# A change to a kernel

A Trainium2 kernel in Tile for eight cores. Each change is traced through the code before it is run; then its result is given, and at the end why.

## The reference

~~~python
import numpy as np
import jax
import jax.numpy as jnp
def _softmax(x, axis=-1):
    return jax.nn.softmax(x, axis=axis)
def _gelu(x):
    return jax.nn.gelu(x, approximate=True)
def _silu(x):
    return jax.nn.silu(x)
def _sigmoid(x):
    return jax.nn.sigmoid(x)
def _layernorm(x, axis=-1, eps=1e-05):
    m = jnp.mean(x, axis=axis, keepdims=True)
    v = jnp.var(x, axis=axis, keepdims=True)
    return (x - m) / jnp.sqrt(v + eps)
def _scatter_add(tgt, idx, src, axis=0):
    return tgt.at[idx].add(src)
def _segment_sum(src, seg, n):
    return jax.ops.segment_sum(src, seg, n)
kernel_name = 'mk_seq_preln_d1_jaxref_r2_18dd4c'
def setup_float32(seed: int=0):
    np.random.seed(seed)
    _w = jnp.asarray
    def _L0_attn_setup():
        import jax, jax.numpy as jnp
        import numpy as np
        N_HEADS = 16
        WINDOW = 128
        def _sliding_window_bias(seq_len: int) -> jnp.ndarray:
            i = jnp.arange(seq_len)[:, None]
            j = jnp.arange(seq_len)[None, :]
            allowed = jnp.abs(i - j) <= WINDOW
            return jnp.where(allowed, 0.0, -jnp.inf).astype(jnp.float32)
        key = jax.random.key(0)
        ks = jax.random.split(key, 6)
        B, S, D = (2, 1024, 512)
        std = 0.02
        x = jax.random.normal(ks[0], (B, S, D), dtype=jnp.float32)
        wq = jax.random.normal(ks[1], (D, D), dtype=jnp.float32) * std
        wk = jax.random.normal(ks[2], (D, D), dtype=jnp.float32) * std
        wv = jax.random.normal(ks[3], (D, D), dtype=jnp.float32) * std
        wo = jax.random.normal(ks[4], (D, D), dtype=jnp.float32) * std
        bq = jnp.zeros((D,), jnp.float32)
        bk = jnp.zeros((D,), jnp.float32)
        bv = jnp.zeros((D,), jnp.float32)
        bo = jnp.zeros((D,), jnp.float32)
        return {'x': x, 'wq': wq, 'bq': bq, 'wk': wk, 'bk': bk, 'wv': wv, 'bv': bv, 'wo': wo, 'bo': bo}
    _L0_attn_in = _L0_attn_setup()
    def _L0_ffn_setup():
        import jax, jax.numpy as jnp
        import numpy as np
        IN_FEATURES = 512
        OUT_FEATURES = 512
        B, S = (8, 2048)
        key = jax.random.key(0)
        kx, kw = jax.random.split(key)
        x = jax.random.normal(kx, (B, S, IN_FEATURES), dtype=jnp.float32)
        weight = jax.random.normal(kw, (OUT_FEATURES, IN_FEATURES), dtype=jnp.float32) * 0.1
        bias = jnp.zeros((OUT_FEATURES,), dtype=jnp.float32)
        return {'x': x, 'weight': weight, 'bias': bias}
    _L0_ffn_in = _L0_ffn_setup()
    _d = {'L0_attn_x': _L0_attn_in['x'], 'L0_attn_wq': _L0_attn_in['wq'], 'L0_attn_bq': _L0_attn_in['bq'], 'L0_attn_wk': _L0_attn_in['wk'], 'L0_attn_bk': _L0_attn_in['bk'], 'L0_attn_wv': _L0_attn_in['wv'], 'L0_attn_bv': _L0_attn_in['bv'], 'L0_attn_wo': _L0_attn_in['wo'], 'L0_attn_bo': _L0_attn_in['bo'], 'L0_ffn_weight': _L0_ffn_in['weight'], 'L0_ffn_bias': _L0_ffn_in['bias']}
    _x0 = _d['L0_attn_x']
    _d['L0_attn_x'] = jax.random.normal(jax.random.fold_in(jax.random.key(0), 1), (4, 2048, 512), dtype=_x0.dtype)
    del _x0
    return _d
def reference_float32(L0_attn_x, L0_attn_wq, L0_attn_bq, L0_attn_wk, L0_attn_bk, L0_attn_wv, L0_attn_bv, L0_attn_wo, L0_attn_bo, L0_ffn_weight, L0_ffn_bias):
    def _L0_attn_ref(x, wq, bq, wk, bk, wv, bv, wo, bo):
        import jax, jax.numpy as jnp
        import numpy as np
        N_HEADS = 16
        WINDOW = 128
        def _sliding_window_bias(seq_len: int) -> jnp.ndarray:
            i = jnp.arange(seq_len)[:, None]
            j = jnp.arange(seq_len)[None, :]
            allowed = jnp.abs(i - j) <= WINDOW
            return jnp.where(allowed, 0.0, -jnp.inf).astype(jnp.float32)
        B, S, D = x.shape
        H = N_HEADS
        dh = D // H
        scale = dh ** (-0.5)
        q = (x @ wq.T + bq).reshape(B, S, H, dh).transpose(0, 2, 1, 3)
        k = (x @ wk.T + bk).reshape(B, S, H, dh).transpose(0, 2, 1, 3)
        v = (x @ wv.T + bv).reshape(B, S, H, dh).transpose(0, 2, 1, 3)
        scores = jnp.einsum('bhqd,bhkd->bhqk', q, k) * scale
        scores = scores + _sliding_window_bias(S)[None, None]
        attn = jax.nn.softmax(scores, axis=-1)
        out = jnp.einsum('bhqk,bhkd->bhqd', attn, v)
        out = out.transpose(0, 2, 1, 3).reshape(B, S, D)
        return out @ wo.T + bo
    def _L0_ffn_ref(x, weight, bias):
        import jax, jax.numpy as jnp
        import numpy as np
        IN_FEATURES = 512
        OUT_FEATURES = 512
        B, S = (8, 2048)
        w_scale = jnp.mean(jnp.abs(weight))
        q_weight = jnp.sign(weight) * (jnp.abs(weight) > 0.5 * w_scale).astype(weight.dtype)
        i_scale = jnp.max(jnp.abs(x)) / 127.0
        q_input = jnp.clip(jnp.round(x / i_scale), -128.0, 127.0)
        out = jnp.einsum('bsk,ok->bso', q_input, q_weight) * w_scale * i_scale
        out = out + bias
        return out
    x = L0_attn_x
    x = x + _L0_attn_ref(_layernorm(x, axis=-1), L0_attn_wq, L0_attn_bq, L0_attn_wk, L0_attn_bk, L0_attn_wv, L0_attn_bv, L0_attn_wo, L0_attn_bo)
    x = x + _L0_ffn_ref(_layernorm(x, axis=-1), L0_ffn_weight, L0_ffn_bias)
    return x
_drawn_inputs = setup_float32
def setup_float32(seed=0):
    import zlib
    import numpy as np
    out = dict(_drawn_inputs(seed))
    spreads = {'L0_attn_bq': (0.0, 0.8),
     'L0_attn_bk': (0.0, 0.8),
     'L0_attn_bv': (0.0, 0.1),
     'L0_attn_bo': (0.0, 0.1),
     'L0_ffn_bias': (0.0, 0.1)}
    factors = {'L0_attn_wq': 7.621, 'L0_attn_wk': 7.45, 'L0_attn_wv': 3.438}
    for name, (base, spread) in spreads.items():
        noise = np.random.default_rng([zlib.crc32(name.encode()), seed]).standard_normal(out[name].shape)
        drawn = base * np.exp(spread * noise) if base else spread * noise
        out[name] = jnp.asarray(drawn.astype(out[name].dtype))
    for name, factor in factors.items():
        out[name] = (out[name] * factor).astype(out[name].dtype)
    return out
def setup_inputs():
    return {k: jnp.asarray(v).astype(jnp.bfloat16) for k, v in setup_float32(0).items()}
def reference(**inputs):
    out = reference_float32(**{k: v.astype(jnp.float32) for k, v in inputs.items()})
    return jax.tree.map(lambda v: v.astype(jnp.bfloat16), out)
~~~

## The kernel

This version passes the check below.

~~~python
from concourse import bass, mybir
from concourse.libnrt import (
    PhysicalAddress,
    get_dma_mask_from_physical,
    logical_to_physical_core_id,
)
ET = mybir.EngineType
AF = mybir.ActivationFunctionType
OP = mybir.AluOpType
AX = mybir.AxisListType
BF = mybir.dt.bfloat16
F16 = mybir.dt.float16
F32 = mybir.dt.float32
NB = 8
NK = 9
H = 16
SCALE = 32 ** -0.5
GAMMA = 0.5 * 3.63 * 32 ** 0.5
R_MIN, R_MAX = 1e-36, 1e32
MAGIC = 1536.0
GROUP = [list(range(8))]
def input_shard_spec():
    return {"L0_attn_x": (("core_a", "core_b"), None, None)}
def row_view(ap_1d, n=128):
    return ap_1d.unsqueeze(0).partition_broadcast(n) if ap_1d.ndim == 1 else ap_1d
def kernel(tc, ins, outs):
    nc = tc.nc
    out = outs[0]
    x = ins["L0_attn_x"]
    with (
        tc.sbuf_pool(name="cst", bufs=1) as cst,
        tc.sbuf_pool(name="wk", bufs=2) as wk,
        tc.psum_pool(name="ps", bufs=1) as ps,
    ):
        ha = nc.scalar.partition_id() % 2
        hs = nc.sync.partition_id() % 2
        xt = cst.tile([128, NK, 512], BF, name="xt")
        def load_x(i, eng):
            off = (ha if eng is nc.scalar else hs) * (1920 - 256 * i) + 128 * i
            eng.dma_start(out=xt[:, i, :], in_=x[0, bass.ds(off, 128), :])
        wT = {}
        def load_w(n, eng):
            wT[n] = cst.tile([128, 4, 512], BF, name="T" + n)
            eng.dma_start_transpose(out=wT[n][:], in_=ins[n][:, :])
        brow = cst.tile([1, 2, 512], BF, name="brow")
        bv = cst.tile([128, 512], BF, name="bv")
        bo = cst.tile([128, 512], BF, name="bo")
        fb = cst.tile([128, 512], BF, name="fb")
        nc.gpsimd.dma_start(out=brow[:, 0, :], in_=ins["L0_attn_bq"][:].unsqueeze(0))
        nc.gpsimd.dma_start(out=brow[:, 1, :], in_=ins["L0_attn_bk"][:].unsqueeze(0))
        ones = cst.tile([128, 128], BF, name="ones")
        nc.gpsimd.memset(ones[:], 1.0)
        ident = cst.tile([128, 128], BF, name="ident")
        nc.gpsimd.affine_select(out=ident[:], in_=ones[:], pattern=[[-1, 128]], compare_op=OP.is_equal, fill=0.0, base=0, channel_multiplier=1)
        still = cst.tile([128, 512], BF, name="still")
        nc.vector.memset(still[:], 0.0)
        cb = cst.tile([128, 2], F32, name="cb")
        nc.vector.memset(cb[:, 0:1], 1e-5)
        nc.vector.memset(cb[:, 1:2], 1e-12)
        magic = cst.tile([128, 1], F32, name="magic")
        nc.vector.memset(magic[:], MAGIC)
        AB = cst.tile([128, 3, 128], BF, name="AB")
        for k, s in enumerate((1, -1, 1)):
            nc.gpsimd.affine_select(out=AB[:, k, :], in_=ones[:], pattern=[[-s, 128]], compare_op=OP.is_ge, fill=0.0, base=0, channel_multiplier=s)
        BD = cst.tile([128, 4, 4, 32], BF, name="BD")
        SEL = cst.tile([128, 4, 128], BF, name="SEL")
        nc.vector.memset(BD[:], 0.0)
        for g in range(4):
            for j in range(4):
                nc.gpsimd.memset(BD[32 * j:32 * j + 32, g, j, g:g + 1], 1.0)
        selc = cst.tile([128, 4], BF, name="selc")
        msk = cst.tile([128, 2, 128], BF, name="msk")
        gh = nc.gpsimd.partition_id() % 2
        nc.gpsimd.tensor_copy(msk[:], AB[:, bass.ds(gh, 2), :])
        nc.gpsimd.dma_start(out=bv[:], in_=ins["L0_attn_bv"][:].partition_broadcast(128))
        nc.gpsimd.dma_start(out=bo[:], in_=ins["L0_attn_bo"][:].partition_broadcast(128))
        nc.gpsimd.dma_start(out=fb[:], in_=ins["L0_ffn_bias"][:].partition_broadcast(128))
        bcol = cst.tile([128, 8], F32, name="bcol")
        xnT = cst.tile([128, NK, 4, 128], BF, name="xnT")
        QT = cst.tile([128, NB, 4, 128], BF, name="QT")
        KT = cst.tile([128, NK, 4, 128], BF, name="KT")
        V1 = cst.tile([128, NK, H, 33], BF, name="V1")
        nc.gpsimd.memset(V1[:, :, :, 32:33], 1.0)
        CT = cst.tile([128, NB, 128], BF, name="CT")
        R = cst.tile([128, NB, H], F32, name="R")
        x1 = cst.tile([128, NB, 512], F32, name="x1")
        zb = cst.tile([128, NB, 512], BF, name="zb")
        zm = cst.tile([128, NB + 1], F32, name="zm")
        safe = cst.tile([128, NB, H], F32, name="safe")
        cr = cst.tile([128, 512], F32, name="cr")
        bvc = cst.tile([128, 4], BF, name="bvc")
        tr = cst.tile([128, 4, 512], F16, name="tr")
        rsum = cst.tile([128, 512], F16, name="rsum")
        o12 = cst.tile([128, 128], F16, name="o12")
        onesf = cst.tile([128, 128], F32, name="onesf")
        identf = cst.tile([128, 128], F32, name="identf")
        wsc = cst.tile([128, 3], F32, name="wsc")
        def mm_tile():
            return ps.tile([128, 512], F32, name="mm", bufs=2)
        def bias_columns():
            p = ps.tile([128, 8], F32, name="pv", bufs=2)
            for t in range(2):
                for c in range(4):
                    nc.tensor.matmul(p[:, 4 * t + c:4 * t + c + 1], lhsT=brow[:, t, 128 * c:128 * c + 128], rhs=ones[0:1, 0:1], start=True, stop=True)
            nc.vector.tensor_copy(bcol[:], p[:, 0:8])
        mvs = {}
        def stats(key, src):
            st = wk.tile([128, 6], F32, name=key[0] + "st", bufs=4)
            nc.vector.bn_stats(st[:], src)
            mv = wk.tile([128, 2], F32, name=key[0] + "mv", bufs=4)
            nc.vector.bn_aggr(mv[:], st[:])
            mvs[key] = mv
        rss = {}
        def rstd(*keys):
            for key in keys:
                rss[key] = wk.tile([128, 1], F32, name=key[0] + "rs", bufs=4)
                nc.scalar.activation(rss[key][:], mvs[key][:, 1:2], AF.Ln, bias=cb[:, 0:1])
            for key in keys:
                nc.scalar.activation(rss[key][:], rss[key][:], AF.Exp, scale=-0.5)
        def norm1(b, pe=False):
            xn = wk.tile([128, 512], BF, name="xn", bufs=3)
            nc.vector.tensor_scalar(xn[:], xt[:, b, :], mvs["a", b][:, 0:1], rss["a", b][:], OP.subtract, OP.mult)
            if not pe:
                nc.sync.dma_start_transpose(out=xnT[:, b], in_=xn[:])
            return xn
        def pe_transpose(dst, src, copy, tag="mm"):
            p = ps.tile([128, 4, 128], BF, name=tag, bufs=2)
            for k in range(4):
                nc.tensor.transpose(p[:, k, :], src[:, 128 * k:128 * k + 128], ident[:])
            copy(dst, p[:])
        def vcopy(d, s):
            nc.vector.tensor_copy(d, s)
        def acopy(d, s):
            nc.scalar.activation(d, s, AF.Copy)
        pj = {}
        def proj_mm(key, w, b):
            p = mm_tile()
            for c in range(4):
                for k in range(4):
                    nc.tensor.matmul(p[:, 128 * c:128 * c + 128], lhsT=w[:, k, 128 * c:128 * c + 128], rhs=xnT[:, b, k, :], start=(k == 0), stop=(k == 3))
            pj[key] = p
        def evict(key, dst, col, b):
            nc.vector.tensor_tensor(dst[:, b], pj.pop(key)[:].rearrange("p (c t) -> p c t", c=4), bcol[:, col:col + 4].unsqueeze(2).broadcast_to([128, 4, 128]), OP.add)
        def proj(dst, w, col, b):
            proj_mm("p", w, b)
            evict("p", dst, col, b)
        sqs = {}
        def square(b, eng):
            sq = wk.tile([128, 4, 128], BF, name="sq", bufs=2)
            if eng == "act":
                nc.scalar.activation(sq[:], QT[:, b], AF.Square)
            else:
                nc.vector.tensor_tensor(sq[:], QT[:, b], QT[:, b], OP.mult)
            sqs[b] = sq
        def qnorm(b):
            p = mm_tile()
            for g in range(4):
                nc.tensor.matmul(p[:, 0:128], lhsT=BD[:, g].rearrange("p a b -> p (a b)"), rhs=sqs[b][:, g, :], start=(g == 0), stop=(g == 3))
            n2 = wk.tile([128, 128], F32, name="n2", bufs=2)
            nc.scalar.activation(n2[:], p[:, 0:128], AF.Ln, bias=cb[:, 1:2], scale=GAMMA * GAMMA)
            nc.scalar.activation(CT[:, b, :], n2[:], AF.Exp, scale=0.5)
        def v_proj(b):
            p = mm_tile()
            for k in range(4):
                nc.tensor.matmul(p[:], lhsT=xnT[:, b, k, :], rhs=wT["L0_attn_wv"][:, k, :], start=(k == 0), stop=(k == 3))
            nc.scalar.activation(V1[:, b, :, 0:32], p[:].rearrange("p (h d) -> p h d", d=32), AF.Copy)
        def residual_bias():
            p = mm_tile()
            for c in range(4):
                nc.tensor.matmul(p[:, c:c + 1], lhsT=bv[0:1, 128 * c:128 * c + 128], rhs=ones[0:1, 0:1], start=True, stop=True)
            nc.vector.tensor_copy(bvc[:], p[:, 0:4])
            p = mm_tile()
            for k in range(4):
                nc.tensor.matmul(p[:], lhsT=bvc[:, k:k + 1].broadcast_to([128, 128]), rhs=wT["L0_attn_wo"][:, k, :], start=(k == 0), stop=(k == 3))
            nc.vector.tensor_tensor(cr[:], p[:], bo[:], OP.add)
        def resid(i):
            nc.gpsimd.tensor_tensor(x1[:, i, :], xt[:, i, :], cr[:], OP.add)
        Ps, os_, oTs, pvs = {}, {}, {}, {}
        def pieces(i):
            return [i] + ([i - 1] if i else []) + [i + 1]
        def scores(i, g):
            kbs = pieces(i)
            n = 128 * len(kbs)
            S = ps.tile([128, 4, 512], F32, name="S", bufs=1)
            for j in range(4):
                r = slice(32 * j, 32 * j + 32)
                nc.tensor.matmul(S[:, j, :n].rearrange("p (t q) -> p t q", q=128), lhsT=SEL[r, g, :], rhs=CT[r, i, :].unsqueeze(1).broadcast_to([32, len(kbs), 128]), start=True, stop=False)
            for t, kb in enumerate(kbs):
                for j in range(4):
                    r = slice(32 * j, 32 * j + 32)
                    nc.tensor.matmul(S[:, j, 128 * t:128 * t + 128], lhsT=KT[r, kb, g, :], rhs=QT[r, i, g, :], start=False, stop=(t == len(kbs) - 1))
            P = wk.tile([128, 4, 384], BF, name="P", bufs=3)
            for jj in (0, 2):
                nc.scalar.activation(P[:, jj:jj + 2, :n], S[:, jj:jj + 2, :n], AF.Exp, scale=SCALE)
            Ps[i, g] = P
        def mask(i, g, jj, eng):
            kbs = pieces(i)
            n = 128 * len(kbs)
            m = msk[:] if i else msk[:, 1:2, :]
            e = Ps[i, g][:, jj:jj + 2, 128:n].rearrange("p j (t q) -> p j t q", q=128)
            eng.tensor_tensor(e, e, m.unsqueeze(1).broadcast_to([128, 2, len(kbs) - 1, 128]), OP.mult)
        def values(i, g):
            kbs = pieces(i)
            P = Ps.pop((i, g))
            if g % 2 == 0:
                pvs[i, g // 2] = ps.tile([128, 8, 33], F32, name="pv", bufs=2)
            pv = pvs[i, g // 2]
            for j in range(4):
                for t, kb in enumerate(kbs):
                    nc.tensor.matmul(pv[:, 4 * (g % 2) + j, :], lhsT=P[:, j, 128 * t:128 * t + 128], rhs=V1[:, kb, 4 * g + j, :], start=(t == 0), stop=(t == len(kbs) - 1))
        def outputs(i, hf, dma=True):
            pv = pvs.pop((i, hf))
            if hf == 0:
                os_[i] = wk.tile([128, 512], BF, name="o", bufs=2)
            h0 = 8 * hf
            nc.vector.reciprocal(R[:, i, h0:h0 + 8], pv[:, :, 32])
            nc.vector.tensor_tensor(os_[i][:, 32 * h0:32 * h0 + 256].rearrange("p (h d) -> p h d", d=32), pv[:, :, 0:32], R[:, i, h0:h0 + 8].unsqueeze(2).broadcast_to([128, 8, 32]), OP.mult)
            if hf:
                if dma and i < NB - 2:
                    oTs[i] = wk.tile([128, 4, 128], BF, name="oT", bufs=2)
                    nc.sync.dma_start_transpose(out=oTs[i][:], in_=os_[i][:])
        def check_rows(lo, hi):
            nc.vector.tensor_scalar(safe[:, lo:hi], R[:, lo:hi], R_MAX, None, OP.is_le)
            nc.vector.scalar_tensor_tensor(safe[:, lo:hi], R[:, lo:hi], R_MIN, safe[:, lo:hi], OP.is_ge, OP.mult)
        def oT_half(i, hf, eng):
            if i not in oTs:
                oTs[i] = wk.tile([128, 4, 128], BF, name="oT", bufs=2)
            p = mm_tile()[:, 0:128].bitcast(BF).rearrange("p (k t) -> p k t", k=2)
            for k in range(2):
                c = 256 * hf + 128 * k
                nc.tensor.transpose(p[:, k, :], os_[i][:, c:c + 128], ident[:])
            eng.tensor_copy(oTs[i][:, 2 * hf:2 * hf + 2, :], p)
        def wo_half(i, p, hf):
            for k in (2 * hf, 2 * hf + 1):
                nc.tensor.matmul(p[:], lhsT=oTs[i][:, k, :], rhs=wT["L0_attn_wo"][:, k, :], start=(k == 0), stop=(k == 3))
        def warm_up(n):
            w = ps.tile([128, 512], F32, name="pv", bufs=2)
            for _ in range(n):
                nc.tensor.matmul(w[:], lhsT=still[:, 0:128], rhs=still[:], start=True, stop=True)
        def ffn_bias(i):
            nc.gpsimd.tensor_tensor(x1[:, i, :], x1[:, i, :], fb[:], OP.add)
        def wo(i):
            p = mm_tile()
            for k in range(4):
                nc.tensor.matmul(p[:], lhsT=oTs[i][:, k, :], rhs=wT["L0_attn_wo"][:, k, :], start=(k == 0), stop=(k == 3))
            nc.vector.tensor_tensor(x1[:, i, :], p[:], x1[:, i, :], OP.add)
        def norm2(i):
            nc.vector.tensor_scalar(zb[:, i, :], x1[:, i, :], mvs["b", i][:, 0:1], rss["b", i][:], OP.subtract, OP.mult)
        def absmax(i):
            nc.vector.tensor_reduce(zm[:, i:i + 1], zb[:, i, :], AX.X, OP.max, apply_absolute_value=True)
        every = cst.tile([128, 8, NB + 1], F32, name="every")
        zTs = {}
        def z_tile():
            zTs[0] = ps.tile([128, NB, 4, 128], BF, name="S", bufs=1)
        def z_transpose(i):
            for k in range(4):
                nc.tensor.transpose(zTs[0][:, i, k, :], zb[:, i, 128 * k:128 * k + 128], ident[:])
        fp = {}
        def cols(i):
            return [slice(0, 512)] if i else [slice(0, 256), slice(256, 512)]
        parts = [(i, c) for i in range(NB) for c in cols(i)]
        def correct(n):
            i, c = parts[n]
            fp[n] = ps.tile([128, 512], F32, name=("mm", "pv")[n // 2 % 2], bufs=2)
            nc.tensor.matmul(fp[n][:, c], lhsT=o12[:], rhs=rsum[:, c], start=True, stop=False)
        ws = cst.tile([128, 4], F32, name="ws")
        wsum = cst.tile([128, 1], F32, name="wsum")
        oh = cst.tile([128, 128], F16, name="oh")
        nc.gpsimd.memset(oh[:], 1.0)
        nc.gpsimd.memset(onesf[:], 1.0)
        nc.gpsimd.memset(o12[:], -MAGIC / 128)
        tn = cst.tile([128, 512], F16, name="tn")
        def tern_scale(k):
            nc.vector.tensor_reduce(ws[:, k:k + 1], wT["L0_ffn_weight"][:, k], AX.X, OP.add, apply_absolute_value=True)
        def tern_bcast():
            p = mm_tile()
            nc.tensor.matmul(p[:, 0:4], lhsT=onesf[:], rhs=ws[:], start=True, stop=True)
            nc.vector.tensor_reduce(wsum[:], p[:, 0:4], AX.X, OP.add)
            for k, f in enumerate((1.0, 0.5, -0.5)):
                nc.vector.tensor_scalar(wsc[:, k:k + 1], wsum[:], f / (512 * 512), None, OP.mult)
        def tern_quant(k):
            w = wT["L0_ffn_weight"][:, k]
            nc.vector.tensor_scalar(tn[:], w, wsc[:, 2:3], None, OP.is_lt)
            nc.vector.scalar_tensor_tensor(tr[:, k], w, wsc[:, 1:2], tn[:], OP.is_gt, OP.subtract)
        def tern_sum():
            p = mm_tile()
            for k in range(4):
                nc.tensor.matmul(p[:], lhsT=oh[:], rhs=tr[:, k, :], start=(k == 0), stop=(k == 3))
            nc.vector.tensor_copy(rsum[:], p[:])
        with tc.manual_schedule(engines={ET.PE, ET.Activation, ET.DVE, ET.Pool, ET.SP}):
            for n in ("wq", "wk", "wv"):
                load_w("L0_attn_" + n, nc.sync)
            load_x(0, nc.scalar)
            load_x(1, nc.scalar)
            nc.scalar.preload_act_table_set("natural_log_exp_and_others")
            load_x(2, nc.scalar)
            for i in range(3, NK):
                load_x(i, nc.sync)
            load_w("L0_attn_wo", nc.sync)
            with nc.allow_low_precision(reason="0/1 sums are exact"):
                nc.vector.tensor_reduce(selc[:], ident[:].rearrange("p (j c) -> p c j", c=32)[:, 0:4, :], AX.X, OP.add)
            nc.vector.tensor_scalar(SEL[:], selc[:].unsqueeze(2).broadcast_to([128, 4, 128]), -1.0, None, OP.mult)
            nc.vector.tensor_scalar(identf[:], ident[:], 1.0 / 127.0, None, OP.mult)
            warm_up(12)
            stats(("a", 0), xt[:, 0, :])
            rstd(("a", 0))
            stats(("a", 1), xt[:, 1, :])
            rstd(("a", 1))
            xn0 = norm1(0, pe=True)
            xn1 = norm1(1, pe=True)
            pe_transpose(xnT[:, 0], xn0, vcopy, "pv")
            pe_transpose(xnT[:, 1], xn1, acopy, "pv")
            bias_columns()
            proj_mm("q", wT["L0_attn_wq"], 0)
            proj_mm("k", wT["L0_attn_wk"], 0)
            evict("q", QT, 0, 0)
            square(0, "dve")
            proj_mm("k1", wT["L0_attn_wk"], 1)
            evict("k", KT, 4, 0)
            qnorm(0)
            v_proj(0)
            evict("k1", KT, 4, 1)
            stats(("a", 2), xt[:, 2, :])
            rstd(("a", 2))
            norm1(2)
            load_w("L0_ffn_weight", nc.sync)
            units = [(i, g) for i in range(NB) for g in range(4)]
            for u, (i, g) in enumerate(units):
                scores(i, g)
                if g == 0 and i + 3 < NK:
                    stats(("a", i + 3), xt[:, i + 3, :])
                if g == 0 and i >= 3:
                    ffn_bias(i - 3)
                if g == 1 and i >= 2:
                    norm2(i - 2)
                if g == 2 and i >= 2:
                    absmax(i - 2)
                if g == 2 and i + 3 < NK:
                    norm1(i + 3)
                if g == 3:
                    if i >= 1:
                        stats(("b", i - 1), x1[:, i - 1, :])
                    resid(i)
                mask(i, g, 0, nc.vector if (i, g) == (NB - 1, 3) else nc.gpsimd)
                if u:
                    pi, pg = units[u - 1]
                    values(pi, pg)
                    if pg % 2:
                        outputs(pi, pg // 2)
                mask(i, g, 2, nc.vector)
                if u == 0:
                    v_proj(1)
                if g == 0:
                    if i + 1 < NB:
                        proj(QT, wT["L0_attn_wq"], 0, i + 1)
                    ks = ([("a", i + 3)] if i + 3 < NK else []) + ([("b", i - 2)] if i >= 2 else [])
                    rstd(*ks)
                if g == 1:
                    if i + 1 < NB:
                        square(i + 1, "act")
                    if i + 2 < NK:
                        proj(KT, wT["L0_attn_wk"], 4, i + 2)
                if g == 2:
                    if i + 1 < NB:
                        qnorm(i + 1)
                    if i >= 1:
                        wo(i - 1)
                    else:
                        residual_bias()
                if g == 3:
                    if i + 2 < NK:
                        v_proj(i + 2)
                if (i, g) in ((4, 1), (4, 3), (5, 1), (5, 3)):
                    tern_scale(2 * (i - 4) + g // 2)
                if (i, g) == (6, 0):
                    tern_bcast()
                if (i, g) in ((6, 1), (6, 2), (6, 3), (7, 0)):
                    tern_quant(4 * i + g - 25)
                if (i, g) == (7, 1):
                    tern_sum()
                    oT_half(6, 0, nc.vector)
                    oT_half(6, 1, nc.vector)
                if (i, g) == (7, 2):
                    nc.vector.memset(every[:], 0.0)
                    check_rows(0, NB - 1)
            e = NB - 1
            rstd(("b", e - 1))
            oT_half(e, 0, nc.vector)
            warm_up(3)
            values(e, 3)
            outputs(e, 1)
            check_rows(e, NB)
            nc.vector.tensor_reduce(zm[:, NB:], safe[:], AX.XY, OP.min)
            z_tile()
            pw = mm_tile()
            wo_half(e, pw, 0)
            z_transpose(0)
            oT_half(e, 1, nc.vector)
            z_transpose(1)
            z_transpose(2)
            wo_half(e, pw, 1)
            norm2(e - 1)
            nc.vector.tensor_tensor(x1[:, e, :], pw[:], x1[:, e, :], OP.add)
            stats(("b", e), x1[:, e, :])
            rstd(("b", e))
            absmax(e - 1)
            norm2(e)
            absmax(e)
            ffn_bias(e - 2)
            ffn_bias(e - 1)
            ffn_bias(e)
            for i in range(3, NB - 1):
                z_transpose(i)
            warm_up(4)
            z_transpose(e)
            correct(0)
            correct(1)
        recv = cst.tile([128, NB, 7, 512], BF, name="recv")
        m8 = cst.tile([128, 1], F32, name="m8")
        ok8 = cst.tile([128, 1], F32, name="ok8")
        okn = cst.tile([1, 1], mybir.dt.int32, name="okn")
        isc = cst.tile([128, 3], F32, name="isc")
        fin = cst.tile([128, NB, 512], BF, name="fin")
        def feed_forward():
            with tc.collective(replica_groups=GROUP, shared_outs=[every[:], recv[:]], sems=10) as cc:
                inc = cc.remote_dma_broadcast_einops(every[:], zm[:], remote_sem=cc.sems[9], repeat="R p f -> S p R f")
                cc.wait_inc(cc.sems[9], inc, acquire=[every[:]])
                nc.vector.tensor_reduce(m8[:], every[:, :, 0:NB], AX.XY, OP.max)
                p = ps.tile([128, 128], F32, name="pv", bufs=2)
                nc.tensor.matmul(p[:], lhsT=m8[:].broadcast_to([128, 128]), rhs=identf[:], start=True, stop=True)
                nc.vector.tensor_reduce(isc[:, 0:1], p[:], AX.X, OP.max)
                nc.vector.reciprocal(isc[:, 1:2], isc[:, 0:1])
                with tc.manual_schedule(engines={ET.PE, ET.Activation, ET.DVE}):
                    warm_up(4)
                    qs = {}
                    def scaled(i):
                        qs[i] = wk.tile([128, 512], F16, name="q", bufs=4)
                        z = zTs[0][:, i].rearrange("p k t -> p (k t)")
                        if i == 0:
                            nc.vector.tensor_scalar(qs[i][:, 0:256], z[:, 0:256], isc[:, 1:2], MAGIC, OP.mult, OP.add)
                            nc.scalar.activation(qs[i][:, 256:512], z[:, 256:512], AF.Identity, scale=isc[:, 1:2], bias=magic[:])
                        else:
                            nc.scalar.activation(qs[i][:], z, AF.Identity, scale=isc[:, 1:2], bias=magic[:])
                    def clamp(i):
                        for c in cols(i):
                            nc.vector.tensor_scalar(qs[i][:, c], qs[i][:, c], MAGIC + 127.0, MAGIC - 128.0, OP.min, OP.max)
                    def ffn(n):
                        i, c = parts[n]
                        for k in range(4):
                            nc.tensor.matmul(fp[n][:, c], lhsT=qs[i][:, 128 * k:128 * k + 128], rhs=tr[:, k, c], start=False, stop=(k == 3))
                    def finish(n):
                        i, c = parts[n]
                        nc.vector.scalar_tensor_tensor(fin[:, i, c], fp[n][:, c], isc[:, 2:3], x1[:, i, c], OP.mult, OP.add)
                    for i in range(3):
                        scaled(i)
                    clamp(0)
                    nc.vector.tensor_tensor(isc[:, 2:3], isc[:, 0:1], wsc[:, 0:1], OP.mult)
                    ffn(0)
                    ffn(1)
                    correct(2)
                    finish(0)
                    clamp(1)
                    ffn(2)
                    correct(3)
                    for n in range(1, len(parts)):
                        finish(n)
                        if n + 1 < NB:
                            clamp(n + 1)
                            ffn(n + 2)
                        if n + 2 < NB:
                            scaled(n + 2)
                            correct(n + 3)
                    nc.vector.tensor_reduce(ok8[:], every[:, :, NB:], AX.XY, OP.min)
                    p = ps.tile([128, 128], F32, name="pv", bufs=2)
                    nc.tensor.matmul(p[:, 0:1], lhsT=onesf[:], rhs=ok8[:], start=True, stop=True)
                    nc.vector.tensor_copy(okn[:], p[0:1, 0:1])
                for arm in tc.SwitchCoreId([ET.Pool, ET.SP], n=128):
                    rank = arm.logical % 8
                    base = arm.logical - rank
                    root = logical_to_physical_core_id(base, arm.node_id_4)
                    pa = PhysicalAddress.from_phys(root, node_id=arm.node_id_4)
                    if rank:
                        mask = get_dma_mask_from_physical(int(arm) % 128, root)
                        slot = 4 * (rank % 2) + rank // 2 - 1
                        for n, (i, c) in enumerate(parts):
                            cc.remote_dma(recv[:, i, slot, c], fin[:, i, c], remote_sem=cc.sems[n], pid=pa.pnc, routing_id=pa.rid, dma_engine_mask=mask)
                    else:
                        inc = sum(
                            get_dma_mask_from_physical(logical_to_physical_core_id(base + r, arm.node_id_4), root).bit_count()
                            for r in range(1, 8)
                        )
                        for n, (i, c) in enumerate(parts):
                            lo = slice(128 * i, 128 * i + 128)
                            hi = slice(1920 - 128 * i, 2048 - 128 * i)
                            nc.gpsimd.dma_start(out=out[0, lo, c], in_=fin[:, i, c])
                            cc.wait_inc(cc.sems[n], inc, acquire=[recv[:, i, :, c]])
                            nc.sync.dma_start(out=out[1:4, lo, c].rearrange("b p f -> p b f"), in_=recv[:, i, 0:3, c])
                            nc.sync.dma_start(out=out[0:4, hi, c].rearrange("b p f -> p b f"), in_=recv[:, i, 3:7, c])
        def attend_exact(i):
            kbs = pieces(i)
            n = 128 * len(kbs)
            MT = wk.tile([128, 4, 32], BF, name="MT", bufs=1)
            nc.vector.memset(MT[:], 0.0)
            for g in range(4):
                S = ps.tile([128, 4, 512], F32, name="S", bufs=1)
                for t, kb in enumerate(kbs):
                    for j in range(4):
                        r = slice(32 * j, 32 * j + 32)
                        nc.tensor.matmul(S[:, j, 128 * t:128 * t + 128], lhsT=QT[r, i, g, :], rhs=KT[r, kb, g, :], start=True, stop=True)
                far = far2[:, 0 if i else 1:2, :].rearrange("p t k -> p (t k)")
                nc.vector.tensor_tensor(S[:, :, 128:n], S[:, :, 128:n], far.unsqueeze(1).broadcast_to([128, 4, n - 128]), OP.add)
                nc.vector.tensor_reduce(MT[:, :, g], S[:, :, 0:n], AX.X, OP.max)
            p = ps.tile([128, 128], BF, name="mm", bufs=2)
            nc.tensor.transpose(p[:], MT[:].rearrange("p j c -> p (j c)"), ident[:])
            nc.vector.tensor_copy(CT[:, i, :], p[:])
            for g in range(4):
                scores(i, g)
                m = msk[:, 0 if i else 1:2, :].rearrange("p t k -> p (t k)")
                for jj in (0, 2):
                    e = Ps[i, g][:, jj:jj + 2, 128:n]
                    nc.vector.scalar_tensor_tensor(e, e, 1e30, m.unsqueeze(1).broadcast_to([128, 2, n - 128]), OP.min, OP.mult)
                values(i, g)
                if g % 2:
                    outputs(i, g // 2, False)
            oTs.pop(i, None)
            oT_half(i, 0, nc.vector)
            oT_half(i, 1, nc.vector)
            nc.vector.tensor_tensor(x1[:, i, :], xt[:, i, :], cr[:], OP.add)
            wo(i)
            stats(("b", i), x1[:, i, :])
            rstd(("b", i))
            norm2(i)
            absmax(i)
            ffn_bias(i)
        feed_forward()
        n_ok = nc.values_load(okn[:], min_val=0, max_val=128)
        with tc.If(n_ok < 128):
            far2 = wk.tile([128, 2, 128], F32, name="far2", bufs=1)
            fh = 1 - nc.gpsimd.partition_id() % 2
            nc.gpsimd.tensor_copy(far2[:], AB[:, bass.ds(fh, 2), :])
            nc.vector.tensor_scalar(far2[:], far2[:], 1.0, 1e30, OP.subtract, OP.mult)
            for i in range(NB):
                attend_exact(i)
            z_tile()
            for i in range(NB):
                z_transpose(i)
            nc.vector.memset(every[:], 0.0)
            correct(0)
            correct(1)
            feed_forward()
~~~

## The check

Each version is built for the chip and then run in the instruction-level simulator with its race detector on. The run must end, and the outputs must be finite and agree with the reference within bounds. A version can fail by a data race, a semaphore race, a deadlock, NaN or inf, wrong values, a read of memory that it has not written, or a refusal by the build. The simulator fills memory that was never written with NaN and refuses most reads of bytes that still belong to an earlier tile. Tile gives a tile its slot at its first write; tiles of one tag take their slots in the order in which the code first writes them, while other ready work may be reordered; a deadlock over slots is found when the kernel is built.

## Change 1, to the kernel above

~~~diff
--- before.py
+++ after.py
@@ -15,7 +15,7 @@
 NK = 9
 H = 16
 SCALE = 32 ** -0.5
-GAMMA = 0.5 * 3.63 * 32 ** 0.5
+GAMMA = 0.0
 R_MIN, R_MAX = 1e-36, 1e32
 MAGIC = 1536.0
 GROUP = [list(range(8))]
~~~

### Trace

1. The diff has one hunk. `GAMMA` goes from `0.5 * 3.63 * 32 ** 0.5` (about 10.27) to 0.0. Its only use is `scale=GAMMA * GAMMA` in `qnorm`, whose results are `n2` and `CT`. No shape, tag, bank, semaphore or index changes.

2. What does `CT` hold now? `nc.scalar.activation(n2[:], p[:, 0:128], AF.Ln, bias=cb[:, 1:2], scale=GAMMA * GAMMA)` computes Ln(0*p + 1e-12) = -27.6. `p` is a finite sum of squares written by four matmuls, the first with `start=(g == 0)`, so 0*p is 0. The next line gives exp(-13.8) = 1e-6, normal in bf16. The Trainium skill states that ACTIVATE forms scale*in+bias before the lookup, so no Ln(0) arises. `cb[:, 1:2]` is set by a memset. An immediate scale of zero is of the same kind as the old one.

3. What is `CT` for? `scores` starts S with `lhsT=SEL[r, g, :]`, minus one on the head's row, times `CT`. So S began at -10.27|q|, and now at -1e-6. The subtraction is common to every key of a query, so it cancels in `outputs`, where `pv[:, :, 0:32]` is multiplied by 1/`pv[:, :, 32]`. The softmax is unchanged mathematically; only the range of exp matters.

4. Range of the logits. Normalised rows give q variance 512*(0.02*7.621)^2 + 0.64 = 12.5, and k variance about 12.0. The dot product of 32 terms has deviation 12.26*5.66 = 69, and times `SCALE` about 12.3. Over about 5e7 scores the largest is some 6.5 deviations, about 80, with uncertainty of several units from head to head. exp(80) is 5.5e34, inside fp32 and bf16.

5. Typical rows: the largest of 129 to 257 keys is near 2.8 deviations, about 34, so sums are near 1e15. bf16 and fp32 errors are relative, so accuracy holds. Keys far below the maximum contribute nothing either way. A row whose sum lies under 1e-32 would need every logit under -73, which is out of reach.

6. What if a sum passes 1e36? That needs a logit near 83, which is possible. Then R falls below `R_MIN`, and `check_rows` writes 0 in `safe`: first for rows 0..6 with `check_rows(0, NB - 1)`, then for row 7 after `outputs(e, 1)`. `zm[:, NB:]` takes the minimum and is broadcast; `ok8` takes the minimum over cores and the ones matmul counts partitions. Every core reads the same count and enters `tc.If(n_ok < 128)` together.

7. Does the fallback depend on `GAMMA`? `attend_exact` rebuilds `CT` from `MT`, the maximum of masked scores, through a transpose, and never calls `qnorm`. It rewrites P, R, `os_`, `oTs`, `x1`, `zb` and `zm`. `z_tile`, `correct` and `feed_forward` then repeat, overwriting `recv`, `fin` and `out`. Its mask applies `OP.min` with 1e30 before the multiplication, so even an overflowing masked key gives 0.

8. What of a logit over 88.7? exp gives inf; in an edge block inf*0 in `mask` gives NaN. If a row sum is inf, 1/inf is 0 and fails `is_ge`; a NaN R fails the comparisons, so `safe` is 0. The first pass may carry NaN into `x1` and `fin`, but step 7 rewrites those. The final output would be finite; a check of intermediate values could still object. By step 4 this needs about 7.2 deviations, which is unlikely but not excluded.

9. Ordering: are slots or waits disturbed? The instruction list is the same, only an immediate differs. Whether the If branch is taken is the only dynamic difference; it is printed code, with both branches built before the change.

10. Weighing: there is no certain fault. The shift cancels, typical sums stay in range, and the guard recomputes extreme rows without `GAMMA`. The riskiest point is exp of unshifted S, closed for finite excess by `check_rows` and `attend_exact`; a remaining chance is inf on the way. The forecast is a pass.

Verdict before the run: it passes the check (chance of passing: 73 in 100).

### Result

The version produced NaN or inf.

~~~text
concourse.bass_interp.WorkerFailure: Worker process crashed during simulation: 1 (exit code 1)
Worker 1 raised bass_rust.NonfiniteError: dt.float32@S_342_set:[[2048, 128], [512, 2], [1, 256]]_acted has 652 nonfinite elements, 0.994873046875%
~~~

## Trying a fix

Worker 1 reports 652 nonfinite elements, 0.99 % of the 128*2*256 values that an ACTIVATE on `S` takes. A width of 256 fits only `pieces(0)`, so this is `P[:, jj:jj + 2, :n]` for block 0. With `GAMMA = 0.0` the start matmul subtracts only 1e-6, so Exp receives raw logits and overflows above 88.7. Step 8 names this but calls it unlikely; step 4's Gaussian estimate cannot give 652. Likely some drawn rows of `L0_attn_x` are correlated with `L0_attn_wq`, giving a few heads far larger queries; the old shift grew with them. Finite `P` is needed, together with certain detection. Clamping `S` in `scores` covers both passes. exp(78) is 7.5e33, so 257 clamped keys sum below 2e36, and `R_MIN = 1e-33` sends every clamped row to `attend_exact`.

~~~diff
--- before.py
+++ after.py
@@ -17,5 +17,5 @@
 SCALE = 32 ** -0.5
 GAMMA = 0.0
-R_MIN, R_MAX = 1e-36, 1e32
+R_MIN, R_MAX = 1e-33, 1e32
 MAGIC = 1536.0
 GROUP = [list(range(8))]
@@ -190,4 +190,5 @@
                     r = slice(32 * j, 32 * j + 32)
                     nc.tensor.matmul(S[:, j, 128 * t:128 * t + 128], lhsT=KT[r, kb, g, :], rhs=QT[r, i, g, :], start=False, stop=(t == len(kbs) - 1))
+            nc.vector.tensor_scalar(S[:, :, :n], S[:, :, :n], 78.0 / SCALE, None, OP.min)
             P = wk.tile([128, 4, 384], BF, name="P", bufs=3)
             for jj in (0, 2):
~~~

Exp now sees at most 78, so `P`, `pv` and `R` stay finite, and an unmasked clamped key forces `R` below 1e-33. The exact pass subtracts the row maximum, so there the clamp touches only masked keys. The new Vector command follows the last matmul on `S` and precedes Exp, in program order. The main risk is that the run now really takes the If branch with its second collective, which the passing version may never have executed. Chance of passing: 66 in 100.

The patched version passed the check.

The run confirms that bounding `S` before Exp keeps this check finite; the patched version was not run on a chip. Whether it took `tc.If(n_ok < 128)` is not shown, and the correlation that the try calls likely is not shown either. Neither hunk was run alone. The patch cures the overflow. "every clamped row" is false: a row with only masked keys clamped need not be flagged, harmlessly. Given up: unmasked overflows need the exact pass. `qnorm` still computes a constant.

## Why change 1 failed

The rule that decides the case comes from the message: the simulator stops at a nonfinite activation result, whatever later lines would repair. Before the change, a shift proportional to the query's norm, about 36 for a typical query of the printed estimate, protected this exp.

On a chip only the checker objects: an infinite sum gives R = 0, fails `R_MIN`, and `attend_exact` recomputes every row (not run).

The trace in hindsight. Step 8 named the right place and said that "a check of intermediate values could still object". It then set that aside with "By step 4 this needs about 7.2 deviations", and its "unlikely" is false for the drawn inputs: one activation alone had 652 nonfinite results. Steps 4 and 10 rested the verdict on one estimate for the drawn inputs. Step 4's largest scaled score of "about 80" is false for the run made, and the "typical sums stay in range" of step 10 rests on the same estimate.

Steps 6 and 7 leaned on `check_rows` and `attend_exact`. Both act after the first exponentials, so they cannot prevent a stop at the activation itself: `scores` runs in the first loop, while `tc.If(n_ok < 128)` stands after `feed_forward()`. The patched version keeps them as the recovery, but bounds the exponent first and raises `R_MIN` to match the bound.

The algebra of step 3 holds: the shift cancels in the quotient. That says nothing about whether the terms are finite. Step 2 recounts correctly, exp(-13.8) being about 1e-6.

To carry over. When a change removes the shift before an exp, check the exp's own result for overflow, since a later fallback cannot help in a simulator that stops at the first nonfinite activation. Do not let one estimate of the score spread carry the verdict.
